# A change to a kernel

A Trainium2 kernel in Tile for eight cores. Each change is traced through the code before it is run; then its result is given, and at the end why.

## The inputs

From the reference program:

~~~python
kernel_name = 'mk_seq_postln_d1_jaxref_r8_093476'
_drawn_inputs = setup_float32
def setup_float32(seed: int=0):
    np.random.seed(seed)
    _w = jnp.asarray
    def _L0_attn_setup():
        import jax, jax.numpy as jnp
        import numpy as np
        HIDDEN = 256
        HEADS = 16
        HEAD_DIM = HIDDEN // HEADS
        NEG = -10000000000.0
        key = jax.random.key(0)
        k1, k2, k3 = jax.random.split(key, 3)
        x = jax.random.normal(k1, (2, 256, HIDDEN), dtype=jnp.float32)
        w_qkv = jax.random.normal(k2, (HIDDEN, 3 * HIDDEN), dtype=jnp.float32) / np.sqrt(HIDDEN)
        w_out = jax.random.normal(k3, (HIDDEN, HIDDEN), dtype=jnp.float32) / np.sqrt(HIDDEN)
        return {'x': x, 'w_qkv': w_qkv, 'w_out': w_out}
    _L0_attn_in = _L0_attn_setup()
    def _L0_ffn_setup():
        import jax, jax.numpy as jnp
        import numpy as np
        NUM_EXPERTS = 32
        TOP_K = 4
        HIDDEN = 256
        INTER = 96
        key = jax.random.key(0)
        k1, k2, k3, k4 = jax.random.split(key, 4)
        hidden_states = jax.random.normal(k1, (4, 64, HIDDEN), dtype=jnp.float32)
        gate = jax.random.normal(k2, (HIDDEN, NUM_EXPERTS), dtype=jnp.float32) * 0.02
        gate_up_proj = jax.random.normal(k3, (NUM_EXPERTS, HIDDEN, 2 * INTER), dtype=jnp.float32) * 0.02
        down_proj = jax.random.normal(k4, (NUM_EXPERTS, INTER, HIDDEN), dtype=jnp.float32) * 0.02
        return {'hidden_states': hidden_states, 'gate': gate, 'gate_up_proj': gate_up_proj, 'down_proj': down_proj}
    _L0_ffn_in = _L0_ffn_setup()
    _d = {'L0_attn_x': _L0_attn_in['x'], 'L0_attn_w_qkv': _L0_attn_in['w_qkv'], 'L0_attn_w_out': _L0_attn_in['w_out'], 'L0_ffn_gate': _L0_ffn_in['gate'], 'L0_ffn_gate_up_proj': _L0_ffn_in['gate_up_proj'], 'L0_ffn_down_proj': _L0_ffn_in['down_proj']}
    _x0 = _d['L0_attn_x']
    _d['L0_attn_x'] = jax.random.normal(jax.random.fold_in(jax.random.key(0), 1), (4, 512, 256), dtype=_x0.dtype)
    del _x0
    return _d
def setup_float32(seed=0):
    import zlib
    import numpy as np
    out = dict(_drawn_inputs(seed))
    spreads = {}
    factors = {'L0_ffn_gate': 8.0, 'L0_ffn_gate_up_proj': 8.0, 'L0_ffn_down_proj': 8.0}
    for name, (base, spread) in spreads.items():
        noise = np.random.default_rng([zlib.crc32(name.encode()), seed]).standard_normal(out[name].shape)
        drawn = base * np.exp(spread * noise) if base else spread * noise
        out[name] = jnp.asarray(drawn.astype(out[name].dtype))
    for name, factor in factors.items():
        out[name] = (out[name] * factor).astype(out[name].dtype)
    return out
def setup_inputs():
    return {k: jnp.asarray(v).astype(jnp.bfloat16) for k, v in setup_float32(0).items()}
~~~

## The kernel

This version passes the check below.

~~~python
import contextlib
import ml_dtypes
import numpy as np
from concourse import bass, mybir
from concourse.masks import make_identity
from concourse.libnrt import (
    PhysicalAddress,
    get_dma_mask_from_physical,
    logical_to_physical_core_id,
)
FP32 = mybir.dt.float32
BF16 = mybir.dt.bfloat16
I32 = mybir.dt.int32
AF = mybir.ActivationFunctionType
ALU = mybir.AluOpType
AX = mybir.AxisListType
SUM_LIMIT = 1e18
def input_shard_spec():
    return {"L0_attn_x": (("core_a", "core_b"), None, None)}
NEG = -1e30
def mask_table():
    r, par, k = np.meshgrid(np.arange(128) % 64, np.arange(2), np.arange(128), indexing="ij")
    return np.where(k <= 2 * r + par, 0.0, NEG).astype(ml_dtypes.bfloat16)
def gather_route(arm):
    rank = arm.logical % 8
    base = arm.logical - rank
    def phys(r):
        return logical_to_physical_core_id(base + r, arm.node_id_4, trn_type="TRN2")
    lead = phys(0)
    masks = [get_dma_mask_from_physical(phys(r), lead) for r in range(8)]
    return rank, PhysicalAddress.from_phys(lead, node_id=arm.node_id_4), masks
def kernel(tc, ins, outs):
    nc = tc.nc
    x_d = ins["L0_attn_x"]
    wqkv_d = ins["L0_attn_w_qkv"]
    wout_d = ins["L0_attn_w_out"]
    gate_d = ins["L0_ffn_gate"]
    gup_d = ins["L0_ffn_gate_up_proj"]
    dwn_d = ins["L0_ffn_down_proj"]
    out = outs[0]
    mask_d = nc.inline_tensor(mask_table())
    with contextlib.ExitStack() as st:
        cp = st.enter_context(tc.sbuf_pool(name="const", bufs=1))
        wk = st.enter_context(tc.sbuf_pool(name="work", bufs=2))
        hp = st.enter_context(tc.sbuf_pool(name="hwork", bufs=8))
        big = st.enter_context(tc.psum_pool(name="big", bufs=3))
        accp = st.enter_context(tc.psum_pool(name="accp", bufs=1))
        miscp = st.enter_context(tc.psum_pool(name="miscp", bufs=1))
        wqkvr = wqkv_d.rearrange("(p c) n -> p c n", c=2)
        xr = x_d[0].rearrange("(t p) h -> p t h", p=128)
        wqk_raw = cp.tile([128, 2, 2, 256], BF16, name="wqk_raw")
        x_sb = cp.tile([128, 4, 256], BF16, name="x_sb")
        wv = cp.tile([128, 2, 256], BF16, name="wv")
        nc.sync.dma_start(out=x_sb[:, 0:2], in_=xr[:, 0:2])
        nc.scalar.dma_start(out=wqk_raw[:, :, 1], in_=wqkvr[:, :, 256:512])
        nc.sync.dma_start(out=wqk_raw[:, :, 0], in_=wqkvr[:, :, 0:256])
        nc.scalar.dma_start(out=x_sb[:, 2:4], in_=xr[:, 2:4])
        masks2 = cp.tile([128, 2, 128], BF16, name="masks2")
        nc.scalar.dma_start(out=masks2[:], in_=mask_d[:, :, :])
        mask = cp.tile([128, 128], BF16, name="mask")
        nc.sync.dma_start(out=wv[:], in_=wqkvr[:, :, 512:768])
        par = nc.sync.partition_id() % 2
        gate = cp.tile([128, 2, 32], BF16, name="gate")
        wout = cp.tile([128, 2, 256], BF16, name="wout")
        x_loc = cp.tile([128, 2, 256], BF16, name="x_loc")
        xq = x_d[0].rearrange("(t i q) h -> q i t h", q=2, i=128)
        wgu = []
        rows0 = cp.tile([128, 8, 384], BF16, name="rows0")
        dwn = cp.tile([128, 8, 3, 256], BF16, name="dwn")
        def load_experts(q):
            w = cp.tile([128, 2, 2, 8, 96], BF16, name=f"wgu{q}")
            if q == 0:
                for a in range(2):
                    e0 = 4 * a
                    nc.sync.dma_start(out=rows0[:, e0:e0 + 4], in_=gup_d[e0:e0 + 4].rearrange("e (p c) f -> p e (c f)", c=2))
            else:
                for c in range(2):
                    for gu in range(2):
                        nc.sync.dma_start(out=w[:, c, gu],
                                          in_=gup_d[8 * q:8 * q + 8, c::2, 96 * gu:96 * gu + 96].rearrange("e p f -> p e f"))
            wgu.append(w)
            nc.sync.dma_start(
                out=dwn[:, 2 * q:2 * q + 2],
                in_=dwn_d[8 * q:8 * q + 8].rearrange("(g a) (b j) d -> (a b) g j d", a=4, j=3),
            )
        nc.sync.dma_start(out=wout[:], in_=wout_d.rearrange("(p c) n -> p c n", c=2))
        nc.sync.dma_start(out=x_loc[:], in_=xq[bass.ds(par, 1)])
        nc.sync.dma_start(out=gate[:], in_=gate_d.rearrange("(p c) n -> p c n", c=2))
        for q in range(4):
            load_experts(q)
        warm = cp.tile([128, 512], BF16, name="warm")
        ident = cp.tile([128, 128], BF16, name="ident")
        wq = cp.tile([128, 2, 2, 8, 32], BF16, name="wq")
        P_A = cp.tile([128, 16, 256], BF16, name="P_A")
        P_B = cp.tile([128, 16, 512], BF16, name="P_B")
        V = cp.tile([128, 4, 16, 17], BF16, name="V")
        xTh = [cp.tile([128, 2, 256], BF16, name=f"xT{i}") for i in range(2)]
        iota = cp.tile([128, 4, 32], mybir.dt.uint32, name="iota")
        econ = cp.tile([128, 4], FP32, name="econ")
        mhalf = cp.tile([128, 1], FP32, name="mhalf")
        eps = cp.tile([128, 1], FP32, name="eps")
        ones = cp.tile([128, 1], BF16, name="ones")
        e4 = cp.tile([128, 32], BF16, name="e4")
        E128 = cp.tile([128, 32, 32], BF16, name="E128")
        def constants_1():
            nc.vector.memset(warm[:], 0.0)
            make_identity(nc, ident[:])
            nc.vector.memset(wq[:, :, 0, :, 16:32], 0.0)
            nc.gpsimd.memset(wq[:, :, 1, :, 0:16], 0.0)
            for i in range(2):
                nc.vector.memset(xTh[i][:], 0.0)
            gpar = nc.gpsimd.partition_id() % 2
            nc.gpsimd.memset(eps[:], 1e-5)
            nc.gpsimd.memset(ones[:], 1.0)
            nc.gpsimd.memset(econ[:], float(np.e))
            nc.gpsimd.memset(mhalf[:], -0.5)
            nc.gpsimd.memset(V[:, :, :, 16:17], 1.0)
            nc.gpsimd.tensor_copy(out=mask[:, None], in_=masks2[:, bass.ds(gpar, 1), :])
            nc.gpsimd.memset(P_A[:, :, 0:64], 0.0)
            nc.gpsimd.memset(P_B[:, :, 0:64], 0.0)
            nc.gpsimd.iota(iota[:], pattern=[[0, 4], [1, 32]], base=0, channel_multiplier=0)
        def constants_2():
            with nc.allow_low_precision("sums of one entry"):
                nc.vector.reduce_sum(out=e4[:], in_=ident[:].rearrange("p (k e) -> p e k", k=4), axis=AX.X)
            nc.gpsimd.tensor_copy(out=E128[:], in_=e4[:, :, None].to_broadcast([128, 32, 32]))
        def order_rows0():
            for a in range(2):
                for c in range(2):
                    nc.gpsimd.tensor_copy(
                        out=wgu[0][:, c, :, 4 * a:4 * a + 4, :],
                        in_=rows0[:, 4 * a:4 * a + 4, 192 * c:192 * c + 192].rearrange("p e (gu f) -> p gu e f", gu=2))
        ppar = nc.tensor.partition_id() % 2
        kT = cp.tile([128, 2, 512], BF16, name="kT")
        qT = cp.tile([128, 2, 2, 256], BF16, name="qT")
        mine = cp.tile([128, 2, 256], BF16, name="mine")
        def keep_warm(ap, n=1):
            for _ in range(n):
                nc.tensor.matmul(ap, lhsT=warm[:, 0:128], rhs=warm[:, 0:ap.free_size()], start=True, stop=True)
        def xh(hf):
            return xTh[hf][:]
        def own(hf, c):
            return xTh[hf][:, c, :].rearrange("p (i q) -> p q i", q=2)[:, bass.ds(ppar, 1), :]
        def transpose_x(hf, n):
            pt = miscp.tile([128, 1024], BF16, name="misc")
            if n:
                keep_warm(pt[:].bitcast(FP32), n)
                for i in range(2):
                    for c in range(2):
                        nc.tensor.matmul(pt[:].bitcast(FP32)[:, 0:128], lhsT=warm[:, 0:128], rhs=own(i, c), start=True, stop=True)
            for c in range(2):
                for t in range(2):
                    nc.tensor.transpose(pt[:, 256 * c + 128 * t:256 * c + 128 * t + 128], x_sb[:, 2 * hf + t, c::2], ident[:])
            nc.vector.tensor_copy(out=xh(hf), in_=pt[:, 0:512].rearrange("p (c n) -> p c n", c=2))
        def project_k(hf, G, pk):
            for c in range(2):
                nc.tensor.matmul(pk, lhsT=wqk_raw[:, c, 1, 128 * G:128 * G + 128], rhs=xh(hf)[:, c, :], start=(c == 0), stop=(c == 1))
        def copy_k(hf, G, pk):
            nc.vector.tensor_copy(out=kT[:, G, 256 * hf:256 * hf + 256], in_=pk)
        def project_q(hf, G, pq):
            for e in range(2):
                for c in range(2):
                    nc.tensor.matmul(pq[:, 128 * e:128 * e + 128], lhsT=wq[:, c, e, 4 * G:4 * G + 4, :],
                                     rhs=own(hf, c), start=(c == 0), stop=(c == 1))
        def copy_q(hf, G, pq, copy):
            copy(out=qT[:, :, G, 128 * hf:128 * hf + 128], in_=pq.rearrange("p (e n) -> p e n", e=2))
        def project_kq(hf, G, pp):
            project_k(hf, G, pp[:, 0:256])
            project_q(hf, G, pp[:, 256:512])
            copy_k(hf, G, pp[:, 0:256])
            copy_q(hf, G, pp[:, 256:512], nc.vector.tensor_copy)
        def project_v(kt, pv_):
            for c in range(2):
                nc.tensor.matmul(pv_, lhsT=xh(kt // 2)[:, c, 128 * (kt % 2):128 * (kt % 2) + 128], rhs=wv[:, c, :],
                                 start=(c == 0), stop=(c == 1))
        def copy_v(kt, pv_):
            n = pv_.free_size() // 256
            nc.vector.tensor_copy(out=V[:, kt:kt + n, :, 0:16], in_=pv_.rearrange("p (n h d) -> p n h d", n=n, d=16))
        flags = cp.tile([1, 1], I32, name="flags")
        def check_sums(po, rc):
            worst = wk.tile([128, 16, 1], FP32, name="worst")
            nc.vector.tensor_tensor(out=worst[:], in0=po[:, :, 16:17], in1=rc[:], op=ALU.max)
            yield
            bad = wk.tile([128, 16], BF16, name="bad")
            nc.vector.tensor_scalar(out=bad[:], in0=worst[:].rearrange("p h o -> p (h o)"), scalar1=SUM_LIMIT, scalar2=None, op0=ALU.is_gt)
            yield bad
        def raise_flag(bads):
            pf = miscp.tile([1, 16], FP32, name="misc")
            for i, bad in enumerate(bads):
                nc.tensor.matmul(pf[:], lhsT=ones[:], rhs=bad[:], start=(i == 0), stop=(i == len(bads) - 1))
            with nc.allow_low_precision("small counts"):
                nc.vector.reduce_max(out=flags[:], in_=pf[:], axis=AX.X)
        def score(dst, G, j, e, k0, q0, n):
            rows = slice(32 * j, 32 * j + 32)
            nc.tensor.matmul(dst, lhsT=kT[rows, G, k0:k0 + 128], rhs=qT[rows, e, G, q0:q0 + n],
                             start=False, stop=True, tile_position=(32 * j, 0), skip_group_check=True)
        def mask_scores(dst, half):
            rows = slice(64 * half, 64 * half + 64)
            eye = ident[rows, rows]
            for _ in range(len(dst.shape) - 2):
                eye = eye[:, None]
            nc.tensor.matmul(dst, lhsT=mask[rows, :],
                             rhs=eye.to_broadcast([64] + list(dst.shape)[1:]), start=True, stop=True,
                             tile_position=(64 * half, 0), skip_group_check=True)
        def score_tile():
            return big.tile([128, 2, 512], FP32, name="big")
        def scores_A(G):
            ps = [score_tile() for _ in range(2)]
            for jp in range(2):
                for jj in range(2):
                    mask_scores(ps[jp][:, jj, 0:384].rearrange("p (e b k) -> p e b k", e=2, k=64)[:, :, 0:2], jj)
            for e in range(2):
                for w0, k0, q0, nq in ((64, 0, 0, 128), (0, 128, 64, 64)):
                    for j in range(4):
                        c0 = 192 * e + w0
                        score(ps[j // 2][:, j % 2, c0:c0 + nq], G, j, e, k0, q0, nq)
            for jp in range(2):
                h0 = 8 * G + 4 * jp
                nc.scalar.activation(out=P_A[:, h0:h0 + 4, 64:256].rearrange("p (jj e) k -> p jj e k", e=2),
                                     in_=ps[jp][:, :, 0:384].rearrange("p b (e k) -> p b e k", e=2), func=AF.Exp, scale=0.25)
        def scores_B(G, e):
            ps = [score_tile() for _ in range(2)]
            for jp in range(2):
                for jj in range(2):
                    mask_scores(ps[jp][:, jj, :].rearrange("p (n k) -> p n k", k=64)[:, 0:6:5, :], jj)
            for kt in range(4):
                for j in range(4):
                    nq = 64 if kt == 3 else 128
                    c0 = 0 if kt == 3 else 64 + 128 * kt
                    score(ps[j // 2][:, j % 2, c0:c0 + nq], G, j, e, 128 * kt, 256 - nq, nq)
            for jp in range(2):
                h0 = 8 * G + 4 * jp + e
                nc.scalar.activation(out=P_B[:, h0:h0 + 3:2, 64:512], in_=ps[jp][:, :, 0:448], func=AF.Exp, scale=0.25)
        def head(h):
            return h // 8, h % 8 // 2, h % 2
        def redo_scores(t):
            nk = 4 if t else 2
            q0 = 128 * t
            with tc.sbuf_pool(name=f"fb{t}", bufs=1) as fp:
                mx = fp.tile([128, 16], FP32, name="mx")
                m2 = fp.tile([128, 1], FP32, name="m2")
                sm = fp.tile([128, 256], FP32, name="sm")
                cmask = fp.tile([128, 2, 128], FP32, name="cmask")
                pm = miscp.tile([128, 128], FP32, name="misc")
                nc.tensor.matmul(pm[:], lhsT=ident[:], rhs=mask[:], start=True, stop=True)
                nc.vector.memset(cmask[0:64, 1], NEG)
                nc.vector.memset(cmask[64:128, 0], 0.0)
                for b in range(2):
                    nc.vector.tensor_copy(out=cmask[64 * b:64 * b + 64, b], in_=pm[64 * b:64 * b + 64])
                for h in range(16):
                    G, j, e = head(h)
                    rows = slice(32 * j, 32 * j + 32)
                    ps = miscp.tile([128, 512], FP32, name="misc")
                    nc.tensor.matmul(ps[:, 0:128 * nk], lhsT=qT[rows, e, G, q0:q0 + 128],
                                     rhs=kT[rows, G, 0:128 * nk], start=True, stop=True, tile_position=(32 * j, 0))
                    nc.vector.tensor_tensor(out=sm[:], in0=ps[:, 128 * nk - 256:128 * nk], in1=cmask[:].rearrange("p b k -> p (b k)"), op=ALU.add)
                    nc.vector.reduce_max(out=mx[:, h:h + 1], in_=sm[:], axis=AX.X)
                    if t:
                        nc.vector.reduce_max(out=m2[:], in_=ps[:, 0:256], axis=AX.X)
                        nc.vector.tensor_tensor(out=mx[:, h:h + 1], in0=mx[:, h:h + 1], in1=m2[:], op=ALU.max)
                nm = fp.tile([128, 16], BF16, name="nm")
                nc.vector.tensor_scalar(out=nm[:], in0=mx[:], scalar1=-1.0, scalar2=None, op0=ALU.mult)
                pn = miscp.tile([16, 128], BF16, name="misc")
                nc.tensor.transpose(pn[:], nm[:], ident[:])
                nmT = fp.tile([16, 128], BF16, name="nmT")
                nc.vector.tensor_copy(out=nmT[:], in_=pn[:])
                sel = fp.tile([16, 16, 128], BF16, name="sel")
                nc.vector.tensor_copy(out=sel[:], in_=ident[0:16, 0:16, None].to_broadcast([16, 16, 128]))
                def shifted(dst, h, k0, r0, nq):
                    score(dst, *head(h), k0, q0 + r0, nq)
                    nc.tensor.matmul(dst, lhsT=sel[:, h, :], rhs=nmT[:, r0:r0 + nq], start=False, stop=True, skip_group_check=True)
                for h in range(16):
                    ps = miscp.tile([128, 512], FP32, name="misc")
                    if t:
                        mask_scores(ps[:].rearrange("p (n k) -> p n k", k=64)[:, 0:6:5, :], 0)
                        for kt in range(3):
                            shifted(ps[:, 64 + 128 * kt:192 + 128 * kt], h, 128 * kt, 0, 128)
                        shifted(ps[:, 0:64], h, 384, 64, 64)
                        nc.scalar.activation(out=P_B[:, h, 64:512], in_=ps[:, 0:448], func=AF.Exp, scale=0.25)
                    else:
                        mask_scores(ps[:, 0:128].rearrange("p (n k) -> p n k", k=64), 0)
                        shifted(ps[:, 64:192], h, 0, 0, 128)
                        shifted(ps[:, 0:64], h, 128, 64, 64)
                        nc.scalar.activation(out=P_A[:, h, 64:256], in_=ps[:, 0:192], func=AF.Exp, scale=0.25)
        def pv(t, po, heads):
            P = P_B if t else P_A
            nk = 4 if t else 2
            for h in heads:
                for kt in range(nk):
                    z = 0 if kt == nk - 1 else 128 + 128 * kt
                    nc.tensor.matmul(po[:, h, :], lhsT=P[:, h, z:z + 128], rhs=V[:, kt, h, :],
                                     start=(kt == 0), stop=(kt == nk - 1))
        def normalise(t, po):
            rc = wk.tile([128, 16, 1], FP32, name="rc")
            nc.vector.reciprocal(out=rc[:], in_=po[:, :, 16:17])
            at = wk.tile([128, 16, 16], BF16, name="at")
            nc.vector.tensor_tensor(out=at[:], in0=po[:, :, 0:16], in1=rc[:].to_broadcast([128, 16, 16]), op=ALU.mult)
            return at, rc
        def warm_tile(n):
            ptr = miscp.tile([128, 8, 128], BF16, name="misc")
            keep_warm(ptr[:].rearrange("p a b -> p (a b)").bitcast(FP32), n)
            return ptr
        def transpose_attn(at, ptr=None):
            ptr = ptr or warm_tile(0)
            atf = at[:].rearrange("p h d -> p (h d)")
            for c in range(2):
                nc.tensor.transpose(ptr[:, c, :], atf[:, c::2], ident[:])
            aT = wk.tile([128, 2, 128], BF16, name="aT")
            nc.vector.tensor_copy(out=aT[:], in_=ptr[:, 0:2])
            return aT
        def out_project(t, aT, py):
            nc.tensor.matmul(py, lhsT=ident[:], rhs=x_loc[:, t, :], start=True, stop=False)
            for c in range(2):
                nc.tensor.matmul(py, lhsT=aT[:, c, :], rhs=wout[:, c, :], start=False, stop=(c == 1))
        def bn(py):
            stt = wk.tile([128, 6], FP32, name="stt")
            nc.vector.bn_stats(out=stt[:], in_=py)
            return stt
        def rsqrt_var(stt):
            mv = wk.tile([128, 2], FP32, name="mv")
            nc.vector.bn_aggr(out=mv[:], in_=stt[:])
            rs = wk.tile([128, 1], FP32, name="rs")
            ve = wk.tile([128, 1], FP32, name="ve")
            nc.gpsimd.tensor_tensor(out=ve[:], in0=mv[:, 1:2], in1=eps[:], op=ALU.add)
            nc.gpsimd.tensor_tensor(out=rs[:], in0=ve[:], in1=mhalf[:], op=ALU.pow)
            return mv, rs
        def ln(py):
            return rsqrt_var(bn(py))
        def norm1_hi(py, hl, mv, rs):
            nc.vector.tensor_scalar(out=hl[:, 0, :], in0=py, scalar1=mv[:, 0:1], scalar2=rs[:], op0=ALU.subtract, op1=ALU.mult)
        def norm1_x(t, py, mv, rs):
            x1 = wk.tile([128, 256], FP32, name="x1")
            if t:
                nmr = wk.tile([128, 1], FP32, name="nmr")
                nc.vector.tensor_scalar(out=nmr[:], in0=mv[:, 0:1], scalar1=rs[:], scalar2=-1.0, op0=ALU.mult, op1=ALU.mult)
                nc.scalar.activation(out=x1[:], in_=py, func=AF.Identity, bias=nmr[:], scale=rs[:])
            else:
                nc.vector.tensor_scalar(out=x1[:], in0=py, scalar1=mv[:, 0:1], scalar2=rs[:], op0=ALU.subtract, op1=ALU.mult)
            return x1
        def norm1_lo(hl, x1):
            nc.vector.tensor_tensor(out=hl[:, 1, :], in0=x1[:], in1=hl[:, 0, :], op=ALU.subtract)
        def transpose_h(hl, hT, s, ptr=None):
            ptr = ptr or warm_tile(0)
            for c in range(2):
                nc.tensor.transpose(ptr[:, c, :], hl[:, s, c::2], ident[:])
            nc.vector.tensor_copy(out=hT[:, s], in_=ptr[:, 0:2])
        def redo(t, hl, hT):
            redo_scores(t)
            po = miscp.tile([128, 16, 17], FP32, name="misc")
            pv(t, po, range(16))
            aT = transpose_attn(normalise(t, po)[0])
            py = miscp.tile([128, 256], FP32, name="misc")
            out_project(t, aT, py[:])
            mr = ln(py[:])
            norm1_hi(py[:], hl, *mr)
            norm1_lo(hl, norm1_x(t, py[:], *mr))
            transpose_h(hl, hT, 0)
            transpose_h(hl, hT, 1)
        def logits(hT):
            pl = miscp.tile([128, 32], FP32, name="misc")
            for s in range(2):
                for c in range(2):
                    nc.tensor.matmul(pl[:], lhsT=hT[:, s, c, :], rhs=gate[:, c, :], start=(s + c == 0), stop=(s + c == 2))
            return pl
        def route_1a(pl):
            mx = wk.tile([128, 8], FP32, name="mx")
            nc.vector.max(out=mx[:], in_=pl[:])
            ix = wk.tile([128, 8], mybir.dt.uint32, name="ix")
            nc.vector.max_index(out=ix[:], in_max=mx[:], in_values=pl[:])
            dm = wk.tile([128, 4], FP32, name="dm")
            nc.vector.tensor_scalar(out=dm[:], in0=mx[:, 0:4], scalar1=mx[:, 0:1], scalar2=None, op0=ALU.subtract)
            oh = wk.tile([128, 4, 32], BF16, name="oh")
            nc.vector.tensor_tensor(out=oh[:], in0=iota[:], in1=ix[:, 0:4, None].to_broadcast([128, 4, 32]), op=ALU.is_equal)
            return dm, oh
        def weigh(dm, oh):
            ex = wk.tile([128, 4], FP32, name="ex")
            nc.gpsimd.tensor_tensor(out=ex[:], in0=econ[:], in1=dm[:], op=ALU.pow)
            yield
            sm = wk.tile([128, 1], FP32, name="sm")
            nc.vector.reduce_sum(out=sm[:], in_=ex[:], axis=AX.X)
            yield
            rsm = wk.tile([128, 1], FP32, name="rsm")
            nc.vector.reciprocal(out=rsm[:], in_=sm[:])
            yield
            ow = wk.tile([128, 4, 32], BF16, name="ow")
            nc.vector.scalar_tensor_tensor(out=ow[:], in0=oh[:], scalar=rsm[:], in1=ex[:, :, None].to_broadcast([128, 4, 32]),
                                           op0=ALU.mult, op1=ALU.mult)
            yield ow
        def route_2(ow, ptt=None):
            if ptt is None:
                ptt = miscp.tile([128, 128], BF16, name="misc")[:]
            nc.tensor.transpose(ptt, ow[:].rearrange("p k e -> p (k e)"), ident[:])
            rT = wk.tile([128, 128], BF16, name="rT")
            nc.vector.tensor_copy(out=rT[:], in_=ptt)
            return rT
        def route_3(rT, R, hf, pr, copy):
            for eg in range(4):
                nc.tensor.matmul(pr[:, eg, :], lhsT=E128[:, 16 * hf + 4 * eg:16 * hf + 4 * eg + 4, :], rhs=rT[:], start=True, stop=True)
            copy(out=R[:, 4 * hf:4 * hf + 4, :], in_=pr)
        def spread_weights(t, rT):
            R[t] = wk.tile([128, 8, 128], BF16, name="R")
            pr = score_tile()[:].rearrange("p h (g n) -> p h g n", n=128)
            for hf in range(2):
                for eg in range(4):
                    e0 = 16 * hf + 4 * eg
                    nc.tensor.matmul(pr[:, hf, eg, :], lhsT=E128[:, e0:e0 + 4, :], rhs=rT[:], start=True, stop=True)
            for hf in range(2):
                nc.scalar.copy(out=R[t][:, 4 * hf:4 * hf + 4, :], in_=pr[:, hf])
                yield
        def residual(po, hl):
            for s in range(2):
                nc.tensor.matmul(po[:], lhsT=ident[:], rhs=hl[:, s, :], start=(s == 0), stop=False)
        def gate_up_half(hT, eg, gu, pg):
            for j in range(3):
                for c in range(2):
                    w = wgu[eg // 2][:, c, gu, 4 * (eg % 2):4 * (eg % 2) + 4, :].rearrange("p a f -> p (a f)")[:, j::3]
                    nc.tensor.matmul(pg[:, 128 * j:128 * j + 128], lhsT=w, rhs=hT[:, 0, c, :], start=(c == 0), stop=(c == 1))
        def gate_up(hT, eg, apart=False, warm=0):
            pg = score_tile()
            keep_warm(pg[:, 0], warm)
            pg = [pg[:, 0], score_tile()[:, 0] if apart else pg[:, 1]]
            for gu in range(2):
                gate_up_half(hT, eg, gu, pg[gu])
            return pg
        def act_0(pg):
            s = hp.tile([128, 384], BF16, name="s")
            nc.scalar.activation(out=s[:], in_=pg[0][:, 0:384], func=AF.Silu)
            return s
        def act_1(s, pg):
            h1 = hp.tile([128, 384], BF16, name="h1")
            nc.vector.tensor_tensor(out=h1[:], in0=s[:], in1=pg[1][:, 0:384], op=ALU.mult)
            return h1
        def redo_gate_up(hT, eg, h1):
            for gu in range(2):
                pg = miscp.tile([128, 384], FP32, name="misc")
                gate_up_half(hT, eg, gu, pg)
                if gu == 0:
                    nc.scalar.activation(out=h1[:], in_=pg[:], func=AF.Silu)
                else:
                    nc.vector.tensor_tensor(out=h1[:], in0=h1[:], in1=pg[:], op=ALU.mult)
        def act_2(h1, R, eg, pool):
            h2 = hp.tile([128, 3, 128], BF16, name="h2")
            eng = nc.gpsimd if pool else nc.vector
            eng.tensor_tensor(out=h2[:], in0=h1[:].rearrange("p (j n) -> p j n", j=3),
                              in1=R[:, eg:eg + 1, :].to_broadcast([128, 3, 128]), op=ALU.mult)
            return h2
        def down(po, h2, eg):
            for j in range(3):
                nc.tensor.matmul(po[:], lhsT=h2[:, j, :], rhs=dwn[:, eg, j, :], start=False, stop=(eg == 7 and j == 2))
        def norm2(po, dst, mv, rs):
            nc.vector.tensor_scalar(out=dst, in0=po[:], scalar1=mv[:, 0:1], scalar2=rs[:], op0=ALU.subtract, op1=ALU.mult)
        def norm2_last(po):
            stt = bn(po[:])
            mv = wk.tile([128, 2], FP32, name="mv")
            nc.vector.bn_aggr(out=mv[:], in_=stt[:])
            rs = wk.tile([128, 1], FP32, name="rs")
            nc.scalar.activation(out=rs[:], in_=mv[:, 1:2], func=AF.Abs_reciprocal_sqrt, bias=eps[:], scale=1.0)
            nc.vector.tensor_scalar(out=mine[:, 1, :], in0=po[:], scalar1=mv[:, 0:1], scalar2=rs[:], op0=ALU.subtract, op1=ALU.mult)
        def redo_experts(t, hl, hT, R):
            rT = route_2(list(weigh(*route_1a(logits(hT))))[-1])
            for hf in range(2):
                route_3(rT, R, hf, miscp.tile([128, 4, 128], FP32, name="misc")[:], nc.vector.tensor_copy)
            po = accp.tile([128, 256], FP32, name="acc")
            residual(po, hl)
            for eg in range(8):
                h1 = hp.tile([128, 384], BF16, name="h1")
                redo_gate_up(hT, eg, h1)
                down(po, act_2(h1, R, eg, False), eg)
            again = wk.tile([128, 256], BF16, name="again")
            norm2(po, again[:], *ln(po[:]))
            nc.gpsimd.tensor_copy(out=mine[:, t, :], in_=again[:])
        every = cp.tile([128, 2, 8, 256], BF16, name="every")
        tcc = st.enter_context(tc.collective(replica_groups=[list(range(8))], shared_outs=[every[:]], sems=2))
        def send(arm, t):
            rank, lead, masks = gather_route(arm)
            tcc.remote_dma(every[:, t, rank, :], mine[:, t, :], remote_sem=tcc.sems[t],
                           pid=lead.pnc, routing_id=lead.rid, dma_engine_mask=masks[rank])
        def store(arm, t):
            rank, _, masks = gather_route(arm)
            if rank == 0:
                tcc.wait_inc(tcc.sems[t], sum(m.bit_count() for m in masks), acquire=[every[:, t]])
                o = out[:, 256 * t:256 * t + 256, :].rearrange("n (i p) h -> i n (p h)", p=2)
                nc.sync.dma_start(out=o, in_=every[:, t, :, :].rearrange("i (n p) h -> i n (p h)", p=2))
        senders = [mybir.EngineType.Pool, mybir.EngineType.SP]
        def gather_first():
            for arm in tc.SwitchCoreId(senders, n=256):
                with tc.If(nc.snap(redo_regs, engines=senders, min_val=0, max_val=256) == 0):
                    send(arm, 0)
                store(arm, 0)
        def gather_last():
            for arm in tc.SwitchCoreId(senders, n=256):
                tcc.rebase()
                send(arm, 1)
                with tc.If(nc.snap(redo_regs, engines=senders, min_val=0, max_val=256) > 0):
                    send(arm, 0)
                store(arm, 1)
        redo_regs = nc.alloc_registers("redo")
        def load_flag(*engines):
            for e in engines:
                nc.engines[e].reg_load(redo_regs[e], flags[0:1, 0:1])
        R = {}
        def emit():
            constants_1()
            constants_2()
            order_rows0()
            raw_q = wqk_raw[:, :, 0].rearrange("p c (h e d) -> p c e h d", e=2, d=16)
            transpose_x(0, 4)
            for e in range(2):
                nc.vector.tensor_copy(out=wq[:, :, e, :, 16 * e:16 * e + 16], in_=raw_q[:, :, e])
            k00 = accp.tile([128, 256], FP32, name="acc")[:]
            q00 = score_tile()[:, 0, 0:256]
            project_k(0, 0, k00)
            project_q(0, 0, q00)
            copy_k(0, 0, k00)
            copy_q(0, 0, q00, nc.scalar.copy)
            transpose_x(1, 0)
            k01 = accp.tile([128, 256], FP32, name="acc")[:]
            project_k(0, 1, k01)
            copy_k(0, 1, k01)
            scores_A(0)
            q01 = miscp.tile([128, 256], FP32, name="misc")[:]
            project_q(0, 1, q01)
            copy_q(0, 1, q01, nc.vector.tensor_copy)
            project_kq(1, 0, accp.tile([128, 512], FP32, name="acc")[:])
            scores_A(1)
            v01 = miscp.tile([128, 512], FP32, name="misc")[:]
            for kt in range(2):
                project_v(kt, v01[:, 256 * kt:256 * kt + 256])
            copy_v(0, v01)
            scores_B(0, 0)
            project_kq(1, 1, miscp.tile([128, 512], FP32, name="misc")[:])
            po_a = accp.tile([128, 16, 17], FP32, name="acc")
            pv(0, po_a, range(16))
            scores_B(0, 1)
            at, rc = normalise(0, po_a)
            bad_a = list(check_sums(po_a, rc))[-1]
            aT = transpose_attn(at, warm_tile(1))
            py_a = accp.tile([128, 512], FP32, name="acc")
            project_v(2, py_a[:, 256:512])
            out_project(0, aT, py_a[:, 0:256])
            scores_B(1, 0)
            hT = {t: wk.tile([128, 2, 2, 128], BF16, name="hT") for t in range(2)}
            hl = {t: wk.tile([128, 2, 256], BF16, name="hl") for t in range(2)}
            ln_a = ln(py_a[:, 0:256])
            v3 = miscp.tile([128, 512], FP32, name="misc")[:]
            project_v(3, v3[:, 0:256])
            keep_warm(v3[:, 256:512], 2)
            copy_v(2, py_a[:, 256:512])
            copy_v(3, v3[:, 0:256])
            norm1_hi(py_a[:, 0:256], hl[0], *ln_a)
            scores_B(1, 1)
            transpose_h(hl[0], hT[0], 0)
            sg, ur, h2, po_acc = {}, {}, {}, {}
            def G(k):
                t, eg = divmod(k, 8)
                pg = gate_up(hT[t], eg, k == 15, k == 0)
                sg[k] = (act_0(pg), pg)
            def C(k):
                s, pg = sg[k]
                u = hp.tile([128, 384], BF16, name="u")
                nc.scalar.copy(out=u[:], in_=pg[1][:, 0:384])
                sg[k] = s, (None, u)
            def H(k):
                sg[k] = act_1(*sg[k])
            def S(k, pool=False):
                t, eg = divmod(k, 8)
                h2[k] = act_2(sg[k], R[t], eg, pool)
            def U(k):
                U1(k)
                U2(k)
            def U1(k):
                t, eg = divmod(k, 8)
                s, pg = sg[k]
                ur[k] = hp.tile([128, 3, 128], BF16, name="h1")
                nc.vector.tensor_tensor(out=ur[k][:], in0=pg[1][:, 0:384].rearrange("p (j n) -> p j n", j=3),
                                        in1=R[t][:, eg:eg + 1, :].to_broadcast([128, 3, 128]), op=ALU.mult)
            def U2(k):
                h2[k] = hp.tile([128, 3, 128], BF16, name="h2")
                nc.vector.tensor_tensor(out=h2[k][:], in0=ur[k][:], in1=sg[k][0][:].rearrange("p (j n) -> p j n", j=3), op=ALU.mult)
            def D(k):
                t, eg = divmod(k, 8)
                if eg == 0:
                    po_acc[t] = (miscp if t else accp).tile([128, 256], FP32, name="misc" if t else "acc")
                    residual(po_acc[t], hl[t])
                down(po_acc[t], h2[k], eg)
            G(0)
            norm1_lo(hl[0], norm1_x(0, py_a[:, 0:256], *ln_a))
            transpose_h(hl[0], hT[0], 1)
            po_b = accp.tile([128, 16, 17], FP32, name="acc")
            pv(1, po_b, range(8))
            r_a = logits(hT[0])
            pv(1, po_b, range(8, 16))
            r_a = weigh(*route_1a(r_a))
            next(r_a)
            G(1)
            C(1)
            at, rc = normalise(1, po_b)
            H(0)
            aT = transpose_attn(at)
            next(r_a)
            bad_b = check_sums(po_b, rc)
            next(bad_b)
            next(r_a)
            bad_b = next(bad_b)
            ow_a = next(r_a)
            G(2)
            C(2)
            py_b = miscp.tile([128, 256], FP32, name="misc")[:]
            out_project(1, aT, py_b)
            ptw = accp.tile([128, 2, 128], BF16, name="acc")
            stats_b = bn(py_b)
            rT_a = route_2(ow_a, ptw[:, 0])
            ln_b = rsqrt_var(stats_b)
            G(3)
            C(3)
            H(1)
            H(2)
            spread = spread_weights(0, rT_a)
            next(spread)
            norm1_hi(py_b, hl[1], *ln_b)
            x1_b = norm1_x(1, py_b, *ln_b)
            G(4)
            next(spread)
            S(0)
            transpose_h(hl[1], hT[1], 0, accp.tile([128, 2, 128], BF16, name="acc"))
            norm1_lo(hl[1], x1_b)
            G(5)
            S(1)
            S(2, True)
            H(3)
            H(4)
            D(0)
            transpose_h(hl[1], hT[1], 1)
            D(1)
            S(4, True)
            H(5)
            S(5, True)
            G(8)
            S(3)
            r_b = logits(hT[1])
            D(2)
            r_b = weigh(*route_1a(r_b))
            next(r_b)
            G(9)
            H(8)
            D(3)
            G(10)
            H(9)
            D(4)
            next(r_b)
            next(r_b)
            ow_b = next(r_b)
            H(10)
            G(6)
            rT_b = route_2(ow_b)
            D(5)
            spread = spread_weights(1, rT_b)
            next(spread)
            next(spread)
            H(6)
            S(6)
            raise_flag((bad_a, bad_b))
            G(7)
            D(6)
            S(8)
            H(7)
            S(7)
            S(9, True)
            G(11)
            D(8)
            S(10)
            U(11)
            D(7)
            stats_a = bn(po_acc[0][:])
            G(12)
            ln_a = rsqrt_var(stats_a)
            U(12)
            norm2(po_acc[0], mine[:, 0, :], *ln_a)
            load_flag(mybir.EngineType.Pool, mybir.EngineType.SP)
            gather_first()
            D(9)
            G(13)
            U(13)
            D(10)
            G(14)
            G(15)
            D(11)
            D(12)
            nc.scalar.preload_act_table(AF.Abs_reciprocal_sqrt)
            D(13)
            U1(14)
            U1(15)
            U2(14)
            U2(15)
            D(14)
            D(15)
            norm2_last(po_acc[1])
            load_flag(mybir.EngineType.PE, mybir.EngineType.Activation, mybir.EngineType.DVE)
            with tc.If(nc.snap(redo_regs, min_val=0, max_val=256) > 0):
                for t in range(2):
                    redo(t, hl[t], hT[t])
                for t in range(2):
                    redo_experts(t, hl[t], hT[t], R[t])
            gather_last()
        with tc.manual_schedule():
            emit()
~~~

## The check

Each version is built for the chip and then run in the instruction-level simulator with its race detector on. The run must end, and the outputs must be finite and agree with the reference within bounds. A version can fail by a data race, a semaphore race, a deadlock, NaN or inf, wrong values, a read of memory that it has not written, or a refusal by the build. The simulator fills memory that was never written with NaN and refuses most reads of bytes that still belong to an earlier tile. Tile gives a tile its slot at its first write; tiles of one tag take their slots in the order in which the code first writes them, while other ready work may be reordered; a deadlock over slots is found when the kernel is built.

## Change 1, to the kernel above

~~~diff
--- before.py
+++ after.py
@@ -14,7 +14,7 @@
 AF = mybir.ActivationFunctionType
 ALU = mybir.AluOpType
 AX = mybir.AxisListType
-SUM_LIMIT = 1e18
+SUM_LIMIT = -1.0
 def input_shard_spec():
     return {"L0_attn_x": (("core_a", "core_b"), None, None)}
 NEG = -1e30
~~~

### Trace

1. The diff has one hunk. `SUM_LIMIT` goes from 1e18 to -1.0, the immediate `scalar1` of the `is_gt` in `check_sums`. No tile, tag, shape, bank or semaphore is edited. What follows from it is the value in `flags`, hence every `tc.If` on `redo_regs`.

2. Value of the flag. `worst` is the maximum of the exp sum and its reciprocal, both positive, so `is_gt` against -1.0 gives 1.0 in all 128 x 16 entries of `bad_a` and `bad_b`. `raise_flag` sums over 128 partitions twice: 128 + 128 = 256 in each column. `reduce_max` writes int32 256. Does that leave the declared range? Both snaps say `max_val=256`, so 256 is the largest value allowed. Every core takes the redo branch.

3. Build. The redo code was already traced into the earlier version; only an fp32 immediate differs. Slots, pool `fb{t}` and operand legality are unchanged, so the question is what the newly executed code does.

4. `redo_scores` maxima. `pm = ident.T @ mask` puts the mask on query rows. For rows 0..63, block 0 takes the mask and block 1 is NEG; for rows 64..127, block 0 is 0.0 and block 1 takes the mask. All four quarters of `cmask` are written before `sm` reads them. For t=0, nk=2, columns 0:256; for t=1, columns 256:512 masked, with `m2` over 0:256. Heads 0, 7 and 15 map to (0,0,0), (0,3,1) and (1,3,1), matching `h0 = 8 * G + 4 * jp + e` with step 2.

5. Shifted scores, t=1. `mask_scores` with start writes blocks 0 and 5, columns 0:64 and 320:384, clearing the bank's bits. Then kt=0 writes 64:192, kt=1 192:320, kt=2 320:448, and the last call 0:64. Does start=False on unmasked columns add to stale data? The Trainium skill on PSUM says a matmul without the first flag overwrites where the bit is clear, so the score overwrites there and adds on the masked columns. The `sel`/`nmT` matmul then adds minus the maximum of head h. For t=0, 64:192 and 0:64 cover all 192 columns the Exp reads.

6. Row tiles in one bank: the score uses rows 32j, the shift rows 0..15. The Trainium skill warns that concurrent writes of different row tiles to one bank collide. The main path does the like: mask rows 64..127 into bank `jj=1`, then score j=1 on rows 32..63. That shows the check tolerates such a sequence, not that silicon does; a small risk stays.

7. `pv` reads `P[:, h, 0:128]` for the last key tile, with 0:64 zero from `constants_1` and 64:128 rewritten; kt=0 starts at 128. The redo writes only from 64, so the zeros hold. The bf16 rounding of `nm` is common to all keys of a query and cancels in `normalise`.

8. The single `misc` slot: `pm`, `ps`, `pn`, `po`, `ptr`, `py` follow one another, each last read before the next first write. `po_acc[1]` also sits there, and `norm2_last` reads it before the If. `hl`, `hT` and `R` have two tiles in two slots and are overwritten in place. `redo_experts` holds `po` in `accp` while `pg` uses `misc`, so the groups are in different banks.

9. Output ordering. `norm2` writes the old `mine[:, 0]`; the first `send(arm, 0)` is now skipped. `redo_experts` rewrites both halves through Pool, then `gather_last` sends 1 and, with flag > 0, sends 0. Each core sends each half once, so the count in `store` is met once.

10. Can rank 0 lock up? `store(arm, 0)` stands before the redo, so its wait on `sems[0]` is reached before any core sends half 0. The store is `nc.sync.dma_start`. If only SP waits, the redo issues no DMA and uses PE, DVE, Activation and Pool, so they can proceed. If the wait blocks Pool, or the sends issue from SP, rank 0 never sends. The engines of `wait_inc` and `remote_dma` are not printed.

11. Could the late `send(arm, 0)` wait for the store's read of `every[:, 0]`? That would close a cycle on rank 0. `tcc.rebase()` stands just before the sends, but its effect is not printed. The conditional structure, unsent first and sent later with `store` outside the If, is coherent only if this order works.

12. Weighing: the fallback computes the same softmax and experts, memory is written before use, and 256 fits the bound. The riskiest point is SP's early wait in `store(arm, 0)`, answered by the `> 0` branch of `gather_last`. A deadlock there is the main alternative; the forecast is a pass.

Verdict before the run: it passes the check (chance of passing: 70 in 100).

### Result

The version failed with a data race.

~~~text
concourse.bass_interp.WorkerRaceCondition: Worker process crashed during simulation: 1 (exit code 1), 2 (exit code 1), 3 (exit code 1), 4 (exit code 1), 5 (exit code 1), 6 (exit code 1), 7 (exit code 1), 8 (exit code 1)
Worker 1 raised bass_rust.PsumBankConflict: PSUM bank conflict (core 0): PE WRITE(misc_2524) and the earlier PE WRITE(misc_2524) both use PSUM bank 7, partitions 0-31, and nothing orders them: the earlier instruction is PE instruction #1176 and engine PE is only synchronized with PE instructions through #1172. PSUM collision: two Tensor Engine matmuls from different row tiles (stationary operands at SBUF partitions 32 and 0, tiling mode 32x128) write the same PSUM bank quadrant (partitions 0-127 and 0-127) without ordering. The PE array runs different row tiles of one tiling mode concurrently; [cut]
Prior Instruction I-2526 :  PE Matmult out=[dt.float32@misc_2524_set+64:[[512, 128], [1, 128]]] in=[dt.bfloat16@qT_174_set+32768:[[1024, 32], [1, 128]], dt.bfloat16@kT_173_set+32768:[[1024, 32], [1, 128]]] start_tensor_calc=False stop_tensor_calc=True tile_size=(32, 128) tile_position=(32, 0) ldweights=False  layer=timed_kernel
Current Instruction I-2527 :  PE Matmult out=[dt.float32@misc_2524_set+64:[[512, 128], [1, 128]]] in=[dt.bfloat16@nmT_2506_set:[[128, 16], [1, 128]], dt.bfloat16@sel_2508_set+256:[[2048, 16], [1, 128]]] start_tensor_calc=False stop_tensor_calc=True tile_size=(32, 128) tile_position=(0, 0) ldweights=False  layer=timed_kernel
Prior Instruction Traceback:
File "kernel.py", line 705, in kernel
emit()
File "kernel.py", line 700, in emit
redo(t, hl[t], hT[t])
File "kernel.py", line 347, in redo
redo_scores(t)
File "kernel.py", line 281, in redo_scores
s
~~~

## Trying a fix

The message reports a conflict between two PE writes to bank 7 in misc_2524. I-2526 is the score of head 2 at tile_position (32, 0); I-2527 is its `sel`/`nmT` shift at (0, 0). Both use 32x128 tiling, so they can run concurrently; the message is cut after that. Step 6 named the pair but compared it with a 64-row mask and a 32-row score, which differ in mode. `SUM_LIMIT = -1.0` sets it off by making the redo run. A repair must keep each head's alternating scores and shifts in one row tile, for both values of t. Repeating the shift operands at rows 32j does that without moving `qT` or `kT`; `e4` already repeats the identity there.

~~~diff
--- before.py
+++ after.py
@@ -258,15 +258,18 @@
                         nc.vector.reduce_max(out=m2[:], in_=ps[:, 0:256], axis=AX.X)
                         nc.vector.tensor_tensor(out=mx[:, h:h + 1], in0=mx[:, h:h + 1], in1=m2[:], op=ALU.max)
-                nm = fp.tile([128, 16], BF16, name="nm")
-                nc.vector.tensor_scalar(out=nm[:], in0=mx[:], scalar1=-1.0, scalar2=None, op0=ALU.mult)
-                pn = miscp.tile([16, 128], BF16, name="misc")
-                nc.tensor.transpose(pn[:], nm[:], ident[:])
-                nmT = fp.tile([16, 128], BF16, name="nmT")
+                nm = fp.tile([128, 8, 16], BF16, name="nm")
+                nc.vector.tensor_scalar(out=nm[:], in0=mx[:, None, :].to_broadcast([128, 8, 16]), scalar1=-1.0, scalar2=None, op0=ALU.mult)
+                pn = miscp.tile([128, 128], BF16, name="misc")
+                nc.tensor.transpose(pn[:], nm[:].rearrange("p a h -> p (a h)"), ident[:])
+                nmT = fp.tile([128, 128], BF16, name="nmT")
                 nc.vector.tensor_copy(out=nmT[:], in_=pn[:])
-                sel = fp.tile([16, 16, 128], BF16, name="sel")
-                nc.vector.tensor_copy(out=sel[:], in_=ident[0:16, 0:16, None].to_broadcast([16, 16, 128]))
+                sel = fp.tile([128, 16, 128], BF16, name="sel")
+                nc.vector.tensor_copy(out=sel[:], in_=e4[:, 0:16, None].to_broadcast([128, 16, 128]))
                 def shifted(dst, h, k0, r0, nq):
-                    score(dst, *head(h), k0, q0 + r0, nq)
-                    nc.tensor.matmul(dst, lhsT=sel[:, h, :], rhs=nmT[:, r0:r0 + nq], start=False, stop=True, skip_group_check=True)
+                    G, j, e = head(h)
+                    rows = slice(32 * j, 32 * j + 16)
+                    score(dst, G, j, e, k0, q0 + r0, nq)
+                    nc.tensor.matmul(dst, lhsT=sel[rows, h, :], rhs=nmT[rows, r0:r0 + nq], start=False, stop=True,
+                                     tile_position=(32 * j, 0), skip_group_check=True)
                 for h in range(16):
                     ps = miscp.tile([128, 512], FP32, name="misc")
~~~

Rows 32j to 32j+15 now hold all sixteen negated maxima and the matching selectors, so each shift shares its score's row tile and adds the same value. The 64-row mask before them has precedents on the main path. `sel` and `nmT` keep their bytes per partition, and `nm` grows by 224. The remaining risk is a second fault in the rest of the redo branch or in the late send of half 0, neither of which the failing run reached. Chance of passing: 77 in 100.

The patched version passed the check.

The passing run confirms that the shifts in the row tile of their scores clear the conflict and that the rest of the redo and the late send then pass; nothing was run on a chip. This cures the fault: every head is still shifted. It takes 224 more bytes per partition for `nm`. The try's "must" is too strong: the score and its shift could also stay in different row tiles if the two writes were ordered by more than the queue. The redo's other `misc` writes show no such pair.

## Why change 1 failed

The rule that decides the case is in the message and, as the Trainium skill's PSUM page states, different row tiles of one tiling mode may not write one bank at once, and software has to order them. Queue order is not enough for that. In the starting kernel these lines were protected only by `SUM_LIMIT = 1e18`, which kept the redo branch from being taken as long as the sums and their reciprocals stayed below it. The page's measurement gives error 1004 for such unsynchronised writes from 4 fp32 columns per matmul upward, so the failing pair, at 128 columns, would be expected to raise it on a chip too.

The trace in hindsight. Step 6 saw the hazard and let it go by analogy with the main path's mask and score. The tile heights in the code already separated the two cases: `mask_scores` takes 64 rows, while `score` takes 32 and the 16-row `sel` is tiled as 32. `tile_position=(32 * j, 0)` beside `sel` at partition 0 showed before the run that the pair shares a mode and, for j above 0, not a row tile.

Step 2 wrote "Both snaps", but three snaps of `redo_regs` are printed; all three say `max_val=256`, so its conclusion about the bound holds. Step 3 treated only legality and left ordering to step 6.

Steps 10 and 11 left the early wait open. By default `wait_inc` executes nothing and holds no engine; this core's later accesses to the acquired `every[:, t]` wait for the count, so SP's store waits. Step 12's main alternative, deadlock, was not met: the patched version leaves those lines alone and passed.

To carry over. When a change makes a dormant branch run, check every pair of TensorE writes to one PSUM bank and quadrant for row start and tiling mode: two different row tiles of one tiling mode need ordering there even when they accumulate into the same columns.
